# A change to a kernel

A Trainium2 kernel in raw Bass. Each change is traced through the code before it is run; then its result is given, and at the end why.

## The inputs

From the reference program:

~~~python
kernel_name = 'mk_adj_ffn_d2_adj_r2_7f5fae'
~~~

The reference program's inputs, by name, type and shape:

~~~text
x: float32 [4096, 128]
adj: float32 [4096, 4096]
L0_gnn_W: float32 [128, 128]
L0_gnn_B: float32 [128]
L0_ffn_W_ih: float32 [512, 128]
L0_ffn_W_hh: float32 [512, 128]
L0_ffn_b_ih: float32 [512]
L0_ffn_b_hh: float32 [512]
L0_ffn_W_lin: float32 [2, 128]
L0_ffn_b_lin: float32 [2]
L0_ffn_fw_att: float32 [1, 128]
L0_ffn_bw_att: float32 [1, 128]
L1_gnn_neigh_W: float32 [128, 128]
L1_gnn_lin_W: float32 [128, 256]
L1_ffn_ln1_w: float32 [128]
L1_ffn_ln2_w: float32 [128]
L1_ffn_wq: float32 [128, 128]
L1_ffn_wk: float32 [64, 128]
L1_ffn_wv: float32 [64, 128]
L1_ffn_wo: float32 [128, 128]
L1_ffn_router_w: float32 [8, 128]
L1_ffn_w1: float32 [8, 341, 128]
L1_ffn_w2: float32 [8, 128, 341]
L1_ffn_w3: float32 [8, 341, 128]
~~~

## The kernel

This version passes the check below. Parts that the changes do not touch are left out, as marked.

~~~python
import concourse.bass as bass
from concourse import mybir
from contextlib import ExitStack
import numpy as np
F32 = mybir.dt.float32
BF16 = mybir.dt.bfloat16
F16 = mybir.dt.float16
I32 = mybir.dt.int32
ACT = mybir.ActivationFunctionType
ALU = mybir.AluOpType
AX = mybir.AxisListType
RMAX = bass.bass_isa.ReduceOp.max
P = 128
N = 4096
NT = N // P
G = 512
NG = N // G
TPG = G // P
NHEAD, NKV, HD = 4, 2, 32
# ... lines 20 to 25 left out
    def __init__(self, eng, sem, start=0):
        self.eng, self.sem, self.start, self.n = eng, sem, start, 0
# ... lines 28 to 44 left out
    def sb(self, name, shape, dt=F32):
        return self.stack.enter_context(self.nc.sbuf_tensor(f"{self.name}_{name}", shape, dt))
    def ps(self, name, shape, dt=F32):
        return self.stack.enter_context(self.nc.psum_tensor(f"{self.name}_{name}", shape, dt))
    def sem(self, name):
        s = self.nc.alloc_semaphore(f"{self.name}_{name}")
        Phase.used.append(s)
        return s
# ... lines 53 to 86 left out
def normalise(nc, name, T, src, dst, dst_t, rms_weight=None, eps=1e-5, tiles=NT):
    with Phase(nc, name) as ph:
# ... lines 89 to 99 left out
        def _(dve):
# ... lines 101 to 107 left out
            if rms_weight is None:
                nc.vector.tensor_scalar(var[:, :], mv[:, :, 1], eps, None, ALU.add).then_inc(var_ready, 1)
            else:
                s.done(nc.vector.tensor_tensor(tmp[:, :], mv[:, :, 0], mv[:, :, 0], ALU.mult))
                nc.vector.scalar_tensor_tensor(out=var[:, :], in0=mv[:, :, 1], scalar=eps, in1=tmp[:, :],
                                               op0=ALU.add, op1=ALU.add).then_inc(var_ready, 1)
# ... lines 114 to 120 left out
            for t in range(tiles):
                if rms_weight is None:
                    nc.vector.tensor_scalar(dst[:, t, :], src[:, t, :], mv[:, t, 0:1], inv[:, t:t + 1],
                                            ALU.subtract, ALU.mult).then_inc(rows_ready, 1)
# ... lines 125 to 138 left out
        def _(act):
            act.wait_ge(var_ready, 1)
            nc.scalar.activation(root[:, :], var[:, :], ACT.Sqrt).then_inc(root_ready, 1)
            for g in range(tiles // TPG if dst_t is not None else 0):
                act.wait_ge(transposed, g + 1)
                nc.scalar.copy(dst_t[:, g * G:(g + 1) * G], tp[g % 2][:, :]).then_inc(copied, 1)
def load(nc, name, *pairs):
    with Phase(nc, f"load_{name}") as ph:
# ... lines 147 to 149 left out
        def _(sp):
            for dst, src in pairs:
                sp.dma_start(dst, src).then_inc(loaded, 16)
            sp.wait_ge(loaded, 16 * len(pairs))
# ... lines 154 to 183 left out
def neighbour_product(nc, T):
    SB = 4
    NP = NT // SB
    NR = 4
    with Phase(nc, "gnn") as ph:
# ... lines 189 to 198 left out
        units = [(g, p) for g in range(NG) for p in range(NP)]
# ... lines 200 to 230 left out
        def _(act):
            for g in range(NG):
                act.wait_ge(multiplied, (g + 1) * NP)
                nc.scalar.copy(T.agg_t[:, g * G:(g + 1) * G], acc[g % 2][:, :]).then_inc(copied, 1)
        @block.vector
        def _(dve):
            for u, (g, p) in enumerate(units):
                dve.wait_ge(loaded[u % NR], 16 * (u // NR + 1))
                if p == 0:
                    if g >= 2:
                        dve.wait_ge(counted, g - 1)
                    nc.vector.tensor_tensor(dsum[g % 2][:, :, :, :], ring[:, u % NR, :, 0:2, :],
                                            ring[:, u % NR, :, 2:4, :], ALU.add).then_inc(ring_added, 1)
                else:
# ... lines 245 to 248 left out
                    nc.vector.tensor_tensor(pair[:, :, :, :], ring[:, u % NR, :, 0:2, :],
                                            ring[:, u % NR, :, 2:4, :], ALU.add).then_inc(ring_added, 1)
                    dve.wait_ge(ring_added, u + 1)
                    nc.vector.tensor_tensor(dsum[g % 2][:, :, :, :], dsum[g % 2][:, :, :, :], pair[:, :, :, :],
                                            ALU.add).then_inc(summed, 1)
# ... lines 254 to 264 left out
def lstm(nc, T):
# ... lines 266 to 270 left out
    with Phase(nc, "lstm") as ph:
# ... lines 272 to 285 left out
        scale = ph.sb("scale", [P, 2])
# ... lines 287 to 328 left out
        def _(pe):
# ... lines 330 to 335 left out
            def step(n):
                t, i = divmod(n, P)
                def part(w, g, k):
# ... lines 339 to 350 left out
                part(0, 2, 1).then_inc(gates_ready, 1)
                part(0, 3, 1).then_inc(gate_o_ready, 1)
# ... lines 353 to 381 left out
        def _(act):
# ... lines 383 to 386 left out
            def step(n):
                t, i = divmod(n, P)
                act.wait_ge(gates_ready, n + 1)
                nc.scalar.activation(tanhs[:, 0:3], gates[t % 2][:, i, :], ACT.Tanh,
                                     scale=unscale).then_inc(tanhs_ready, 1)
                act.wait_ge(gate_o_ready, n + 1)
                nc.scalar.activation(tanh_o[:, :], gate_o[t % 2][:, i:i + 1], ACT.Tanh,
                                     scale=unscale).then_inc(tanh_o_ready, 1)
                act.wait_ge(c_ready, n + 1)
                nc.scalar.activation(tanh_c, c_twice, ACT.Tanh, scale=0.5).then_inc(tanh_c_ready, 1)
# ... lines 397 to 404 left out
            def beside(v):
# ... lines 406 to 418 left out
                if q is not None and r in (7, 12):
# ... lines 420 to 422 left out
                    nc.scalar.activation(sens[:, q % 2, c], sens[:, q % 2, c], ACT.Exp, scale=-2.0).then_inc(sens_ready, 1)
                t = tile_at(v, 12, 0)
                if t is not None:
                    act.wait_ge(transposed, t + 1)
                    nc.scalar.copy(T.xn_t[:, t * P:(t + 1) * P], tp[:, :]).then_inc(xt_ready, 1)
# ... lines 428 to 434 left out
        def _(dve):
            s = Steps(dve, chain)
            s.mark(nc.vector.tensor_tensor(T.bias_rows[:, 0, :], T.bias_rows[:, 0, :], T.bias_rows[:, 1, :], ALU.add))
            s.sync()
            for g, src in enumerate(GATES):
                cols = slice(src * P, (src + 1) * P)
# ... lines 441 to 445 left out
            nc.vector.tensor_reduce(largest[:, 0:1], wtmp[:, :, :], AX.XY, ALU.max,
                                    apply_absolute_value=True).then_inc(largest_ready, 1)
            dve.wait_ge(largest_of_all, 1)
            s.done(nc.vector.tensor_scalar(scale[:, 0:1].bitcast(I32), largest[:, 1:2].bitcast(I32), 0x7F800000, None,
                                           ALU.bitwise_and))
            s.done(nc.vector.tensor_scalar(scale[:, 0:1], scale[:, 0:1], 2.0 ** -20, None, ALU.max))
            nc.vector.tensor_scalar(scale[:, 1:2], scale[:, 0:1], 2.0 ** -13, None, ALU.mult).then_inc(scale_ready, 1)
            dve.wait_ge(scale_ready, 1)
            s.done(nc.vector.reciprocal(scale[:, 0:1], scale[:, 1:2]))
            for w in (win, bias, wtmp):
                s.mark(nc.vector.tensor_scalar(w[:, :, :], w[:, :, :], scale[:, 0:1], None, ALU.mult))
            s.sync()
            s.done(nc.vector.tensor_copy(wrec[:, 0, :, :], wtmp[:, :, :]))
            s.done(nc.vector.tensor_tensor(wrec[:, 1, :, :], wtmp[:, :, :], wrec[:, 0, :, :], ALU.subtract))
# ... lines 460 to 463 left out
            def step(n):
                dve.wait_ge(tanhs_ready, n + 1)
                dve.wait_ge(c_kept, n + 1)
                nc.vector.scalar_tensor_tensor(out=terms[:, :], in0=tanhs[:, 0:2], scalar=1.0, in1=tanhs[:, 2:4],
                                               op0=ALU.add, op1=ALU.mult, accum_out=c_twice).then_inc(c_ready, 1)
                dve.wait_ge(tanh_c_ready, n + 1)
                dve.wait_ge(tanh_o_ready, n + 1)
                nc.vector.scalar_tensor_tensor(out=h_parts[:, n % NH, 0:1], in0=tanh_o[:, :], scalar=1.0,
                                               in1=tanh_c, op0=ALU.add, op1=ALU.mult).then_inc(high_ready, 1)
                nc.vector.scalar_tensor_tensor(out=T.hid_t[:, n:n + 1], in0=tanh_o[:, :], scalar=1.0,
                                               in1=tanh_c, op0=ALU.add, op1=ALU.mult).then_inc(full_ready, 1)
                dve.wait_ge(full_ready, n + 1)
                dve.wait_ge(high_ready, n + 2)
                nc.vector.tensor_tensor(h_parts[:, n % NH, 1:2], T.hid_t[:, n:n + 1], h_parts[:, n % NH, 0:1],
                                        ALU.subtract).then_inc(low_ready, 1)
                dve.wait_ge(c_ready, n + 1)
                nc.vector.tensor_scalar(tanhs[:, 3:4], c_twice, 0.5, None, ALU.mult).then_inc(c_kept, 1)
            def beside(v):
                r = v % PERIOD
                q = quad_at(v, 0)
                if q is not None and r < NPIECE:
                    c = slice(r * PIECE, min((r + 1) * PIECE, G)) if r != NPIECE - 1 else slice(r * PIECE, G)
# ... lines 486 to 490 left out
                if q is not None and NPIECE <= r < NPIECE + QUAD:
                    j = r - NPIECE
                    c = slice(j * P, (j + 1) * P)
# ... lines 494 to 500 left out
                if t is not None:
                    dve.wait_ge(multiplied, (t + 1) * NT)
                    nc.vector.tensor_tensor(T.x[:, t, :], T.x[:, t, :], acc[t % 2][:, :], ALU.add).then_inc(x_added, 1)
# ... lines 504 to 514 left out
                if t is not None:
# ... lines 516 to 518 left out
                    nc.vector.tensor_scalar(var[:, :], mv[:, 1:2], 1e-5, None, ALU.add).then_inc(var_ready, 1)
# ... lines 520 to 525 left out
                if t is not None:
                    dve.wait_ge(shifted_ready, t + 1)
                    nc.vector.tensor_scalar(inv[0][:, :].bitcast(I32), shifted[:, :], -1.0, FIRST_GUESS, ALU.mult,
                                            ALU.add).then_inc(guess_ready, 1)
                t = tile_at(v, 11, 14)
                if t is not None:
# ... lines 532 to 534 left out
                    nc.vector.tensor_scalar(row[:, :], T.x[:, t, :], mv[:, 0:1], inv[1][:, :], ALU.subtract,
# ... lines 536 to 541 left out
        def _(pool):
# ... lines 543 to 545 left out
            for t in range(NT):
# ... lines 547 to 549 left out
                for k in range(3):
# ... lines 551 to 553 left out
                    s.done(nc.gpsimd.tensor_scalar(left[:, :], left[:, :], -0.5, 1.5, ALU.mult, ALU.add))
# ... lines 555 to 558 left out
def add_sequence_sums(nc, T):
    with Phase(nc, "sums") as ph:
# ... lines 561 to 608 left out
        def _(dve):
# ... lines 610 to 616 left out
            s.mark(nc.vector.tensor_tensor(cols[:, 2:3], cols[:, 0:1], cols[:, 1:2], ALU.subtract))
            nc.vector.tensor_scalar(cols[:, 3:4], cols[:, 0:1], -1.0, None, ALU.mult).then_inc(ready, 1)
            for g in range(NG):
                c = slice(g * G, (g + 1) * G)
                dve.wait_ge(one_ready, g + 1)
                s.done(nc.vector.scalar_tensor_tensor(out=cls[:, :], in0=logit[g % 2][:, 0, :], scalar=blin[:, 0:1],
                                                      in1=one[g % 2][:, :], op0=ALU.add, op1=ALU.is_lt))
# ... lines 624 to 626 left out
                s.done(nc.vector.tensor_tensor_scan(out=inc[:, c], data0=w[:, c], data1=zero[:, :],
                                                    initial=start, op0=ALU.add, op1=ALU.add))
            s.done(nc.vector.tensor_tensor(cols[:, 4:5], inc[:, N - 1:N], cols[:, 1:2], ALU.mult))
            def add_back(g):
                dve.wait_ge(transposed, g + 1)
                o = T.x[:, TPG * g:TPG * (g + 1), :]
                nc.vector.tensor_tensor(o, o, back[g % 2][:, :, :], ALU.add).then_inc(added, 1)
            for g in range(NG):
                c = slice(g * G, (g + 1) * G)
                s.done(nc.vector.scalar_tensor_tensor(out=T.hid_t[:, c], in0=inc[:, c], scalar=cols[:, 2:3],
                                                      in1=T.hid_t[:, c], op0=ALU.mult, op1=ALU.add))
                s.done(nc.vector.scalar_tensor_tensor(out=T.hid_t[:, c], in0=w[:, c], scalar=cols[:, 3:4],
                                                      in1=T.hid_t[:, c], op0=ALU.mult, op1=ALU.add))
                nc.vector.tensor_scalar(T.hid_t[:, c], T.hid_t[:, c], cols[:, 4:5], None,
                                        ALU.add).then_inc(update_ready, 1)
# ... lines 642 to 644 left out
def combine_neighbours(nc, T):
    with Phase(nc, "combine") as ph:
# ... lines 647 to 655 left out
        def _(pe):
            pe.wait_ge(loaded, 16)
            for g in range(NG):
                if g >= 2:
                    pe.wait_ge(added, g - 1)
                for k in range(TPG):
                    c = slice((TPG * g + k) * P, (TPG * g + k + 1) * P)
# ... lines 663 to 666 left out
        def _(dve):
            for g in range(NG):
                dve.wait_ge(multiplied, g + 1)
                for k in range(TPG):
                    t = TPG * g + k
                    last = nc.vector.scalar_tensor_tensor(out=T.x[:, t, :], in0=nb[g % 2][:, k, :],
                                                          scalar=T.deg[:, t:t + 1], in1=T.x[:, t, :],
                                                          op0=ALU.mult, op1=ALU.add)
# ... lines 675 to 677 left out
                nc.vector.tensor_tensor(o, o, own[g % 2][:, :, :], ALU.add).then_inc(added, 1)
def split_heads(nc, T):
    NQ, NK = NHEAD * HD, NKV * HD
    with Phase(nc, "heads") as ph:
# ... lines 682 to 685 left out
        largest = ph.sb("largest", [P, 2])
        largest_of_all = ph.sb("largest_of_all", [P, 2])
        largest_ln = ph.sb("largest_ln", [P, 1])
        unscale = ph.sb("unscale", [P, 2])
        scale = ph.sb("scale", [P, 2])
# ... lines 691 to 697 stand in the diff
        q_turned = [ph.ps(f"q_turned{i}", [P, G]) for i in range(2)]
        k_plain, k_turned = ph.ps("k_plain", [P, G]), ph.ps("k_turned", [P, G])
        vp = [ph.ps(f"vp{i}", [P, TPG, NK]) for i in range(2)]
        w_loaded, ln_loaded, wv_loaded = ph.sem("w_loaded"), ph.sem("ln_loaded"), ph.sem("wv_loaded")
        chain, largest_ready, all_ready, weights_ready = (ph.sem(n) for n in ("chain", "largest_ready", "all_ready", "weights_ready"))
# ... lines 703 to 705 left out
        q_ready, k_ready, ones_ready = ph.sem("q_ready"), ph.sem("k_ready"), ph.sem("ones_ready")
        q_high_ready, q_low_ready = ph.sem("q_high_ready"), ph.sem("q_low_ready")
        k_high_ready, k_low_ready = ph.sem("k_high_ready"), ph.sem("k_low_ready")
        q_high_placed, q_low_placed, k_high_placed, k_low_placed = (
            [ph.sem(f"{n}_placed{i}") for i in range(2)] for n in ("q_high", "q_low", "k_high", "k_low"))
        ks_ready = ph.sem("ks_ready")
        block = ph.block()
        def rows(i):
            return slice(i * HD, (i + 1) * HD)
        @block.sync
        def _(sp):
# ... lines 717 to 719 left out
            def load_tables(g):
# ... lines 721 to 723 left out
                sp.dma_start(cos[g % 2][:, :], T.D["cos"][:, g * G:(g + 1) * G]).then_inc(tables[g % 2], 16)
                sp.dma_start(sin[g % 2][:, :], T.D["sin"][:, g * G:(g + 1) * G]).then_inc(tables[g % 2], 16)
            def place(g):
                c = slice(g * G, (g + 1) * G)
                sp.wait_ge(q_high_ready, g + 1)
# ... lines 729 to 740 stand in the diff
                sp.wait_ge(k_high_placed[i], 16 * NKV * (NG // 2))
                sp.wait_ge(k_low_placed[i], 16 * NKV * (NG // 2))
        @block.tensor
        def _(pe):
            pe.wait_ge(wv_loaded, 16)
            pe.wait_ge(weights_ready, 2)
            for g in range(NG):
# ... lines 748 to 760 left out
                nc.tensor.matmul(k_plain[:, :], wqk[:, 2 * NQ:2 * NQ + 2 * NK], x, start=True, stop=True)
                nc.tensor.matmul(k_turned[:, :], wqk[:, 2 * NQ + 2 * NK:], x, start=True, stop=True).then_inc(k_projected, 1)
        @block.vector
        def _(dve):
            s = Steps(dve, chain)
            dve.wait_ge(w_loaded, 16)
            nc.vector.tensor_reduce(largest[:, 0:1], raw[:, 0:NQ], AX.X, ALU.max, apply_absolute_value=True)
            nc.vector.tensor_reduce(largest[:, 1:2], raw[:, 2 * NQ:2 * NQ + 2 * NK], AX.X, ALU.max,
                                    apply_absolute_value=True).then_inc(largest_ready, 1)
            dve.wait_ge(ln_loaded, 16)
            s.mark(nc.vector.tensor_reduce(largest_ln[:, :], ln[:, :], AX.X, ALU.max, apply_absolute_value=True))
# ... lines 772 to 780 left out
            s.mark(nc.vector.reciprocal(scale[:, :], unscale[:, :]))
            s.mark(nc.vector.scalar_tensor_tensor(out=T.score_unit[:, :], in0=unscale[:, 0:1],
                                                  scalar=float(1.0 / np.sqrt(np.float32(HD))), in1=unscale[:, 1:2],
                                                  op0=ALU.mult, op1=ALU.mult))
            s.sync()
            nc.vector.tensor_scalar(wqk[:, 0:2 * NQ], raw[:, 0:2 * NQ], scale[:, 0:1], None,
                                    ALU.mult).then_inc(weights_ready, 1)
            nc.vector.tensor_scalar(wqk[:, 2 * NQ:], raw[:, 2 * NQ:], scale[:, 1:2], None,
                                    ALU.mult).then_inc(weights_ready, 1)
            def turn(g):
# ... lines 791 to 793 left out
                if g >= 2:
                    dve.wait_ge(q_low_ready, g - 1)
                    dve.wait_ge(q_high_ready, g - 1)
                    dve.wait_ge(q_ready, g - 1)
                nc.vector.tensor_tensor(q[b][:, :], q_plain[b][:, :], cos[b][:, :], ALU.mult)
# ... lines 799 to 808 stand in the diff
                dve.wait_ge(v_ready, g + 1)
                nc.vector.tensor_copy(T.v[:, TPG * g:TPG * (g + 1), :, :],
                                      vp[b][:, :, :].rearrange("p t (k d) -> p t k d", k=NKV)).then_inc(v_stored, 1)
                if g >= 2:
                    dve.wait_ge(q_low_placed[b], 16 * NHEAD * (g // 2))
                    dve.wait_ge(k_low_placed[b], 16 * NKV * (g // 2))
# ... lines 815 to 821 stand in the diff
                    lows(g - 1)
            lows(NG - 1)
        @block.gpsimd
        def _(pool):
            for h in range(NKV):
                nc.gpsimd.memset(T.ks[h][3 * HD:3 * HD + 2, :], MAX_UNIT).then_inc(ks_ready, 1)
            pool.wait_ge(ks_ready, NKV)
# ... lines 829 to 831 left out
            def place_low(g):
                c = slice(g * G, (g + 1) * G)
                pool.wait_ge(k_low_ready, g + 1)
                for h in range(NKV):
                    pool.dma_start(T.ks[h][rows(2), c], k_low[g % 2][rows(2 * h), :]).then_inc(k_low_placed[g % 2], 16)
            for g in range(NG):
                b = g % 2
# ... lines 839 to 845 stand in the diff
        @block.scalar
        def _(act):
            def place_low(g):
                c = slice(g * G, (g + 1) * G)
                act.wait_ge(q_low_ready, g + 1)
                for h in range(NHEAD):
                    act.dma_start(T.qs[h][rows(1), c], q_low[g % 2][rows(h), :]).then_inc(q_low_placed[g % 2], 16)
            for g in range(NG):
                b = g % 2
                c = slice(g * G, (g + 1) * G)
                if g >= 2:
                    act.wait_ge(q_high_placed[b], 16 * 2 * NHEAD * (g // 2))
                    act.wait_ge(k_high_placed[b], 16 * NKV * (g // 2))
# ... lines 859 to 865 stand in the diff
                if g >= 1:
# ... lines 867 to 877 stand in the diff
        scored, reduced, neg_ready = ph.sem("scored"), ph.sem("reduced"), ph.sem("neg_ready")
        high_ready, halves_ready = ph.sem("high_ready"), ph.sem("halves_ready")
# ... lines 880 to 885 stand in the diff
        def _(pe):
            def flatten(g):
                pe.wait_ge(halves_ready, TPG * (g + 1))
                if g >= 1:
                    pe.wait_ge(placed, g)
# ... lines 891 to 893 left out
                                                   T.ident16[:, :])
                last.then_inc(flat_ready, 1)
            for u, (g, k, h, c) in enumerate(units):
                if (k, h, c) == (1, 0, 0) and g >= 1:
                    flatten(g - 1)
# ... lines 899 to 904 stand in the diff
                    last = nc.tensor.matmul(o, T.qs[h][0:K, t * P:(t + 1) * P], T.ks[h // 2][0:K, s * G:(s + 1) * G],
                                            start=True, stop=(s != g))
                    if s == g:
                        last = nc.tensor.matmul(o, T.ident16[:, :], T.future_keys[:, k, :], start=False, stop=True)
                last.then_inc(scored, 1)
            flatten(NG - 1)
        @block.vector
        def _(dve):
            for u, (g, k, h, c) in enumerate(units):
                w = min(2, g + 1 - 2 * c)
                t = g * TPG + k
# ... lines 916 to 923 stand in the diff
                        dve.wait_ge(halves_ready, t - 1)
                    nc.vector.tensor_reduce(neg[:, k % 2, :], part[:, k % 2, :, 0:g // 2 + 1], AX.X, ALU.max,
                                            negate=True).then_inc(neg_ready, 1)
                    dve.wait_ge(neg_ready, t + 1)
                    if g >= 2:
# ... lines 929 to 932 left out
                    nc.vector.scalar_tensor_tensor(out=halves[g % 2][:, k, :, 1], in0=neg[:, k % 2, :],
                                                   scalar=1 / MAX_UNIT, in1=halves[g % 2][:, k, :, 0],
                                                   op0=ALU.mult, op1=ALU.subtract).then_inc(halves_ready, 1)
        @block.gpsimd
        def _(pool):
            def part(i):
                return T.v_parts[:, :, :, i * HD:(i + 1) * HD]
            s = Steps(pool, split)
            s.done(nc.gpsimd.tensor_copy(part(0), T.v[:, :, :, :]))
            s.done(nc.gpsimd.tensor_tensor(T.v[:, :, :, :], T.v[:, :, :, :], part(0), ALU.subtract))
            s.done(nc.gpsimd.tensor_copy(part(1), T.v[:, :, :, :]))
# ... lines 944 to 954 stand in the diff
    NB = 4
    BEHIND = 4
    with Phase(nc, "attend") as ph:
        sc = [ph.ps(f"sc{i}", [P, 2, G]) for i in range(2)]
        heads = [ph.ps(f"heads{h}", [VW, G]) for h in range(NHEAD)]
        exp32 = [T.xn_t[:, i * 2 * G:(i + 1) * 2 * G].rearrange("p (k q) -> p k q", k=2) for i in range(NB)]
        high = [ph.sb(f"high{i}", [P, 2, G], F16) for i in range(NB)]
        low = [ph.sb(f"low{i}", [P, 2, G], F16) for i in range(NB)]
# ... lines 963 to 966 left out
        scored, exps_ready, multiplied = ph.sem("scored"), ph.sem("exps_ready"), ph.sem("multiplied")
# ... lines 968 to 971 left out
        units = [(g, 2 * pair, h) for g in range(NG) for pair in range(2 * (g + 1)) for h in range(NHEAD)]
        first_of = [units.index((g, 0, 0)) for g in range(NG)] + [len(units)]
        def queries(u):
            g, tile, h = units[u]
            return slice(2 * P if tile == TPG * g + 2 else 0, G)
# ... lines 977 to 982 left out
        def _(sp):
            sp.wait_ge(wo_zeroed, 1)
            for part in range(3):
                sp.dma_start(wo[part * HD:(part + 1) * HD, :, 0:P],
                             T.D["wo"].rearrange("(h d) o -> d h o", d=HD)).then_inc(loaded, 16)
        @block.tensor
        def _(pe):
            def score(u):
                g, tile, h = units[u]
# ... lines 992 to 994 left out
                for k in range(2):
                    o = sc[u % 2][:, k, c]
                    last = nc.tensor.matmul(o, T.ks[h // 2][0:K, (tile + k) * P:(tile + k + 1) * P],
                                            T.qs[h][0:K, g * G + c.start:(g + 1) * G],
# ... lines 999 to 1002 left out
                last.then_inc(scored, 1)
            def multiply(u):
                g, tile, h = units[u]
# ... lines 1006 to 1009 left out
                for k in range(2):
                    values = T.v_parts[:, tile + k, h // 2, :]
                    for part in (high, low):
                        last = nc.tensor.matmul(heads[h][:, c], values, part[u % NB][:, k, c],
                                                start=(tile == 0 and k == 0 and part is high),
                                                stop=True, skip_group_check=True)
                last.then_inc(multiplied, 1)
            def project(g, k):
                if g * TPG + k >= 2:
                    pe.wait_ge(added, g * TPG + k - 1)
                for h in range(NHEAD):
                    o = sc[k % 2][:, h // 2, (h % 2) * (P + 1):(h % 2 + 1) * (P + 1)]
# ... lines 1022 to 1025 left out
            for u in range(len(units)):
# ... lines 1027 to 1040 left out
            for u in range(len(units) - BEHIND, len(units)):
# ... lines 1042 to 1046 left out
        def _(act):
            unit = act.alloc_register("score_unit")
            act.reg_load(unit, T.score_unit[0:1, 0:1].bitcast(I32))
            def heads_away(g):
# ... lines 1051 to 1053 left out
                for h in range(NHEAD):
                    nc.scalar.copy(ot[:, h, :], heads[h][:, :]).then_inc(heads_out, 1)
            for u in range(len(units)):
                c = queries(u)
                act.wait_ge(scored, u + 1)
                if u >= NB:
                    act.wait_ge(low_ready, u - NB + 1)
                exp = nc.scalar.activation(exp32[u % NB][:, :, c], sc[u % 2][:, :, c], ACT.Exp, bias=PROB_SHIFT,
                                           scale=unit)
                if u % 2:
                    if u >= NB:
                        act.wait_ge(multiplied, u - NB + 1)
                    exp = nc.scalar.activation(high[u % NB][:, :, c], sc[u % 2][:, :, c], ACT.Exp, bias=PROB_SHIFT,
                                               scale=unit)
# ... lines 1068 to 1078 left out
        def _(dve):
            def add_tile(g, k):
                t = TPG * g + k
                dve.wait_ge(projected, t + 1)
                s2 = sc[k % 2][:, :, 0:2 * (P + 1)].rearrange("p a (b c) -> p a b c", b=2)
# ... lines 1084 to 1088 left out
                for h in range(NHEAD):
                    ins = nc.vector.scalar_tensor_tensor(out=T.xn[:, t, :], in0=s2[:, h // 2, h % 2, 0:P],
                                                         scalar=inv[:, k % 2, h:h + 1], in1=T.xn[:, t, :],
                                                         op0=ALU.mult, op1=ALU.add)
# ... lines 1093 to 1096 left out
            for u in range(len(units)):
# ... lines 1098 to 1104 left out
                nc.vector.tensor_tensor(low[u % NB][:, :, c], exp32[u % NB][:, :, c], high[u % NB][:, :, c],
                                        ALU.subtract).then_inc(low_ready, 1)
# ... lines 1107 to 1113 left out
def route(nc, T):
    with Phase(nc, "route") as ph:
# ... lines 1116 to 1125 left out
        high16 = ph.sb("high16", [P, NT, NE], F16)
# ... lines 1127 to 1134 left out
        def _(sp):
# ... lines 1136 to 1138 left out
            for c, (h0, hn) in enumerate(HCH):
# ... lines 1140 to 1158 left out
        def _(act):
            act.wait_ge(less_max_ready, 1)
            nc.scalar.activation(e[:, :, :], logits[:, :, :], ACT.Exp).then_inc(exps_ready, 1)
            for g in range(NG):
                act.wait_ge(transposed, g + 1)
                act.wait_ge(route_zeroed, 1)
                nc.scalar.copy(T.route_t[0:2 * NE, g * G:(g + 1) * G], back[g % 2][:, :]).then_inc(copied, 1)
        @block.vector
        def _(dve):
# ... lines 1168 to 1172 left out
            s.mark(nc.vector.tensor_reduce(T.largest[:, 0:1], T.xn_t[:, 0:N], AX.X, ALU.max,
                                           apply_absolute_value=True))
            for j, (w, w_loaded) in enumerate(((T.w1, w1_loaded), (T.w3, w3_loaded))):
                dve.wait_ge(w_loaded, 16)
                s.mark(nc.vector.tensor_reduce(T.largest[:, 1 + j:2 + j], w[:, :, :], AX.XY, ALU.max,
# ... lines 1178 to 1180 left out
            s.done(nc.vector.tensor_reduce(neg[:, :], logits[:, :, :], AX.X, ALU.max, negate=True))
            nc.vector.tensor_tensor(logits[:, :, :], logits[:, :, :], wide(neg[:, :]), ALU.add).then_inc(less_max_ready, 1)
            dve.wait_ge(exps_ready, 1)
            s.done(nc.vector.tensor_reduce(s1[:, :], e[:, :, :], AX.X, ALU.add))
# ... lines 1185 to 1191 left out
            s.mark(nc.vector.tensor_tensor(s1[:, :], top[:, :, 0], top[:, :, 1], ALU.add))
            s.sync()
            s.done(nc.vector.tensor_scalar(s1[:, :], s1[:, :], 1e-9, None, ALU.add))
# ... lines 1195 to 1210 left out
            nc.vector.scalar_tensor_tensor(out=parts[:, :, 1, :], in0=hot[:, 0, :, :], scalar=ROUTE_SCALE,
                                           in1=high16[:, :, :], op0=ALU.mult, op1=ALU.subtract).then_inc(weights_ready, 1)
def experts(nc, T, out):
    NC = len(HCH)
    FIRST_AND_OTHERS = (slice(0, 1), slice(1, NE))
    with Phase(nc, "experts") as ph:
        w13 = ph.sb("w13", [P, 2, 2, NE, HID], F16)
        f = [ph.sb(f"f{i}", [P, 2, G], F16) for i in range(2)]
        sel = ph.sb("sel", [P, NE, P], F16)
        top = ph.sb("top", [P, 3])
        scale = ph.sb("scale", [P, 2])
# ... lines 1222 to 1247 left out
        def _(pe):
# ... lines 1249 to 1251 left out
            def ups(g, b, e):
# ... lines 1253 to 1259 left out
                for c, (h0, hn) in enumerate(HCH):
                    u = NC * e + c
                    pe.wait_ge(hidden_ready, LEAD + g * (NE * NC) + u - 1)
                    for j in range(2):
                        for n, (wp, fp) in enumerate(((0, 0), (0, 1), (1, 0))):
# ... lines 1265 to 1267 left out
            def downs(g, e):
                pe.wait_ge(scaled_ready, LEAD + g * NE + e - 1)
                for c, (h0, hn) in enumerate(HCH):
# ... lines 1271 to 1293 left out
        def _(act):
            lead(act, weight_ready, silu_ready, f_high)
            def high_of_f(g, b):
                nc.scalar.activation(f[b][:, 0, :], T.xn_t[:, bass.ds(g * G, G)], ACT.Copy,
                                     scale=scale[:, 0:1]).then_inc(f_high, 1)
            act.wait_ge(scale_ready, 1)
            high_of_f(0, 0)
            for which in FIRST_AND_OTHERS:
                for j, w in enumerate((T.w1, T.w3)):
                    nc.scalar.activation(w13[:, j, 0, which, :], w[:, which, :], ACT.Copy,
                                         scale=scale[:, 1:2]).then_inc(w_high, 1)
            with act.Fori(0, NG // 2) as gg:
                for b in range(2):
                    g = gg * 2 + b
                    for e in range(NE):
# ... lines 1309 to 1313 left out
                        nc.scalar.copy(weight[e % 2][:, :], spread[:, :]).then_inc(weight_ready, 1)
                        for c, (h0, hn) in enumerate(HCH):
# ... lines 1316 to 1318 left out
                            nc.scalar.activation(act_out[u % 2][0:hn, :], up[u % 2][0][0:hn, :],
                                                 ACT.Silu, scale=unscale[0:hn, 2:3]).then_inc(silu_ready, 1)
        @block.vector
        def _(dve):
# ... lines 1323 to 1332 left out
            s.mark(nc.vector.reciprocal(scale[:, :], unscale[:, 0:2]))
            s.sync()
            nc.vector.tensor_scalar(top[:, 0:1], top[:, 0:1], 1.0, None, ALU.mult).then_inc(scale_ready, 1)
            def low_of_f(g, b):
                dve.wait_ge(f_high, LEAD + g + 1)
                nc.vector.scalar_tensor_tensor(out=f[b][:, 1, :], in0=T.xn_t[:, bass.ds(g * G, G)], scalar=scale[:, 0:1],
                                               in1=f[b][:, 0, :], op0=ALU.mult, op1=ALU.subtract).then_inc(f_low, 1)
            def add_group(g):
                o = T.x[:, bass.ds(g * TPG, TPG), :].rearrange("p t c -> p (t c)")
                n = T.xn[:, bass.ds(g * TPG, TPG), :].rearrange("p t c -> p (t c)")
                nc.vector.tensor_tensor(o, o, n, ALU.add).then_inc(summed, 1)
                dve.wait_ge(summed, g + 1)
                dve.wait_ge(back_ready, LEAD + g + 1)
                nc.vector.tensor_tensor(o, o, back[:, :, :].rearrange("p t c -> p (t c)"), ALU.add).then_inc(added, 1)
            low_of_f(0, 0)
            for n, which in enumerate(FIRST_AND_OTHERS):
                for j, w in enumerate((T.w1, T.w3)):
                    dve.wait_ge(w_high, 2 * n + j + 1)
                    nc.vector.scalar_tensor_tensor(out=w13[:, j, 1, which, :], in0=w[:, which, :], scalar=scale[:, 1:2],
                                                   in1=w13[:, j, 0, which, :], op0=ALU.mult,
                                                   op1=ALU.subtract).then_inc(w_low, 1)
            with dve.Fori(0, NG // 2) as gg:
                for b in range(2):
# ... lines 1356 to 1362 left out
                    for e in range(NE):
                        if e == 3:
                            low_of_f(g + 1, 1 - b)
                        for c, (h0, hn) in enumerate(HCH):
# ... lines 1367 to 1380 left out
        def _(pool):
# ... lines 1382 to 1385 left out
            for part in range(2):
                pool.wait_ge(sel_ready, part + 1)
                nc.gpsimd.affine_select(out=sel[:, :, :], in_=sel[:, :, :], compare_op=ALU.not_equal,
                                        fill=1 / ROUTE_SCALE, base=-part * NE, pattern=[[-1, NE], [0, P]],
                                        channel_multiplier=1).then_inc(sel_ready, 1)
            pool.wait_ge(zeroed, 1)
            with pool.Fori(0, NG) as g:
                for e in range(NE):
# ... lines 1394 to 1396 left out
                    if e == 0:
                        nc.gpsimd.tensor_tensor(total[0][:, :], zero[:, :], scaled[0][:, :],
                                                ALU.add).then_inc(total_ready, 1)
                    else:
                        pool.wait_ge(total_ready, LEAD + g * NE + e)
                        nc.gpsimd.tensor_tensor(total[e % 2][:, :], total[(e - 1) % 2][:, :], scaled[e % 2][:, :],
                                                ALU.add).then_inc(total_ready, 1)
# ... lines 1404 to 1423 left out
def program(nc, D, out):
    T = Tensors()
    Phase.used.clear()
    with ExitStack() as ctx:
        def sb(name, shape, dt=F32):
            return ctx.enter_context(nc.sbuf_tensor(name, shape, dt))
        T.x = sb("x", [P, NT, P])
        T.xn = sb("xn", [P, NT, P])
        T.xn_t = sb("xn_t", [P, N + G])
        T.ident = sb("ident", [P, P])
        T.ones = sb("ones", [P, P])
        T.tiny = sb("tiny", [P, 1])
        T.D = D
# ... lines 1437 to 1464 left out
        with ExitStack() as third:
            def sb3(name, shape, dt=F32):
                return third.enter_context(nc.sbuf_tensor(name, shape, dt))
            with ExitStack() as fourth:
                T.h1 = fourth.enter_context(nc.sbuf_tensor("h1", [P, NT, P], F32))
                T.ln_w = fourth.enter_context(nc.sbuf_tensor("ln_w", [P, P], F32))
                load(nc, "ln1", (T.ln_w[:, :], D["ln1"].broadcast_to([P, P])))
# ... lines 1472 to 1477 stand in the diff
            T.past_queries = sb3("past_queries", [P, TPG, G], BF16)
            with ExitStack() as till_attend:
                T.v = till_attend.enter_context(nc.sbuf_tensor("v", [P, NT, NKV, HD], F32))
                split_heads(nc, T)
                T.future_keys = till_attend.enter_context(nc.sbuf_tensor("future_keys", [P, TPG, G], BF16))
# ... lines 1483 to 1485 left out
        with ExitStack() as fifth:
            T.route_t = fifth.enter_context(nc.sbuf_tensor("route_t", [P, N], F16))
# ... lines 1488 to 1497 left out
def rope_tables():
    inv = 1.0 / 10000.0 ** (np.arange(0, HD, 2, dtype=np.float32) / HD)
    freqs = np.outer(np.arange(N, dtype=np.float32), inv)
    emb = np.concatenate([freqs, freqs], axis=-1)
    cos, sin = np.cos(emb).T, np.sin(emb).T
    sign = np.where(np.arange(HD) < HD // 2, -1.0, 1.0).astype(np.float32)[:, None]
    return np.tile(cos, (P // HD, 1)), np.tile(sin * sign, (P // HD, 1))
def adjacency_blocks(adj):
    return np.ascontiguousarray(adj.reshape(NT, P, NT, P).transpose(0, 3, 2, 1)).reshape(NT, P, NT * P)
def layouts(inputs):
# ... lines 1508 to 1510 left out
    cos, sin = rope_tables()
    heads = np.concatenate([a["L1_ffn_wq"], a["L1_ffn_wk"]]).reshape(NHEAD + NKV, HD, P)
    swapped = np.concatenate([heads[:, HD // 2:], heads[:, :HD // 2]], axis=1)
    twice = lambda w: np.repeat(w, 2, axis=0)
    wqk = np.concatenate([heads[:NHEAD], swapped[:NHEAD], twice(heads[NHEAD:]), twice(swapped[NHEAD:])])
    return {
# ... lines 1517 to 1524 left out
        "cos": cos, "sin": sin, "router_w": t(a["L1_ffn_router_w"]),
# ... lines 1526 to 1538 left out
~~~

## The check

Each version is built for the chip and then run in the instruction-level simulator with its race detector on. The run must end, and the outputs must be finite and agree with the reference within bounds. A version can fail by a data race, a semaphore race, a deadlock, NaN or inf, wrong values, a read of memory that it has not written, or a refusal by the build. The simulator fills memory that was never written with NaN and refuses most reads of bytes that still belong to an earlier tile.

## Change 1, to the kernel above

~~~diff
--- before.py
+++ after.py
@@ -691,7 +691,10 @@
         cos = [ph.sb(f"cos{i}", [P, G]) for i in range(2)]
         sin = [ph.sb(f"sin{i}", [P, G]) for i in range(2)]
         q, qs = ([ph.sb(f"{n}{i}", [P, G]) for i in range(2)] for n in ("q", "qs"))
-        k, ks = ([ph.sb(f"{n}{i}", [P, G]) for i in range(2)] for n in ("k", "ks"))
+        k, ks = ([ph.sb(f"{n}{i}", [P, G]) for i in range(m)] for n, m in (("k", 3), ("ks", 2)))
+        d = ph.sb("d", [P, G])
+        d_high, d_low = ph.sb("d_high", [P, G], F16), ph.sb("d_low", [P, G], F16)
+        d_ready, d_high_ready, d_low_ready, d_placed = (ph.sem(n) for n in ("d_ready", "d_high_ready", "d_low_ready", "d_placed"))
         q_high, q_low = ([ph.sb(f"{n}{i}", [P, G], F16) for i in range(2)] for n in ("q_high", "q_low"))
         k_high, k_low = ([ph.sb(f"{n}{i}", [P, G], F16) for i in range(2)] for n in ("k_high", "k_low"))
         q_plain = [ph.ps(f"q_plain{i}", [P, G]) for i in range(2)]
@@ -729,12 +732,21 @@
                 for h in range(NHEAD):
                     for i in (0, 2):
                         sp.dma_start(T.qs[h][rows(i), c], q_high[g % 2][rows(h), :]).then_inc(q_high_placed[g % 2], 16)
+            def place_difference(p):
+                c = slice(p * G, (p + 1) * G)
+                sp.wait_ge(d_low_ready, p + 1)
+                for h in range(NKV):
+                    sp.dma_start(T.kd[h][0:2 * HD, c], d_high[2 * h * HD:2 * (h + 1) * HD, :]).then_inc(d_placed, 16)
+                    sp.dma_start(T.kd[h][rows(2), c], d_low[rows(2 * h), :]).then_inc(d_placed, 16)
             load_tables(0)
             load_tables(1)
             for g in range(NG):
                 if g + 2 < NG:
                     load_tables(g + 2)
                 place(g)
+                if g % 2 == 0 and 1 <= g // 2 <= NPAIR:
+                    place_difference(g // 2 - 1)
+            sp.wait_ge(d_placed, 16 * 2 * NKV * NPAIR)
             for i in range(2):
                 sp.wait_ge(q_high_placed[i], 16 * 2 * NHEAD * (NG // 2))
                 sp.wait_ge(q_low_placed[i], 16 * NHEAD * (NG // 2))
@@ -799,10 +811,12 @@
                 nc.vector.tensor_tensor(qs[b][:, :], q_turned[b][:, :], sin[b][:, :], ALU.mult).then_inc(q_turned_by, 1)
                 dve.wait_ge(k_projected, g + 1)
                 if g >= 2:
-                    dve.wait_ge(k_low_ready, g - 1)
-                    dve.wait_ge(k_high_ready, g - 1)
                     dve.wait_ge(k_ready, g - 1)
-                nc.vector.tensor_tensor(k[b][:, :], k_plain[:, :], cos[b][:, :], ALU.mult)
+                if g >= 3:
+                    dve.wait_ge(k_low_ready, g - 2)
+                    dve.wait_ge(k_high_ready, g - 2)
+                    dve.wait_ge(d_ready, min((g - 1) // 2, NPAIR))
+                nc.vector.tensor_tensor(k[g % 3][:, :], k_plain[:, :], cos[b][:, :], ALU.mult)
                 nc.vector.tensor_tensor(ks[b][:, :], k_turned[:, :], sin[b][:, :], ALU.mult).then_inc(k_turned_by, 1)
             def lows(g):
                 b = g % 2
@@ -815,7 +829,16 @@
                 dve.wait_ge(q_high_ready, g + 1)
                 nc.vector.tensor_tensor(q_low[b][:, :], q[b][:, :], q_high[b][:, :], ALU.subtract).then_inc(q_low_ready, 1)
                 dve.wait_ge(k_high_ready, g + 1)
-                nc.vector.tensor_tensor(k_low[b][:, :], k[b][:, :], k_high[b][:, :], ALU.subtract).then_inc(k_low_ready, 1)
+                nc.vector.tensor_tensor(k_low[b][:, :], k[g % 3][:, :], k_high[b][:, :], ALU.subtract).then_inc(k_low_ready, 1)
+                p = g // 2
+                if b and p < NPAIR:
+                    if p >= 1:
+                        dve.wait_ge(d_placed, 16 * 2 * NKV * p)
+                    nc.vector.tensor_tensor(d[:, :], k[(g - 1) % 3][:, :], k[g % 3][:, :], ALU.subtract).then_inc(d_ready, 1)
+                    dve.wait_ge(d_ready, p + 1)
+                    nc.vector.tensor_copy(d_high[:, :], d[:, :]).then_inc(d_high_ready, 1)
+                    dve.wait_ge(d_high_ready, p + 1)
+                    nc.vector.tensor_tensor(d_low[:, :], d[:, :], d_high[:, :], ALU.subtract).then_inc(d_low_ready, 1)
             for g in range(NG):
                 turn(g)
                 if g >= 1:
@@ -839,7 +862,7 @@
                 pool.wait_ge(q_turned_by, g + 1)
                 nc.gpsimd.tensor_tensor(q[b][:, :], q[b][:, :], qs[b][:, :], ALU.add).then_inc(q_ready, 1)
                 pool.wait_ge(k_turned_by, g + 1)
-                nc.gpsimd.tensor_tensor(k[b][:, :], k[b][:, :], ks[b][:, :], ALU.add).then_inc(k_ready, 1)
+                nc.gpsimd.tensor_tensor(k[g % 3][:, :], k[g % 3][:, :], ks[b][:, :], ALU.add).then_inc(k_ready, 1)
                 if g >= 1:
                     place_low(g - 1)
             place_low(NG - 1)
@@ -859,7 +882,7 @@
                 act.wait_ge(q_ready, g + 1)
                 nc.scalar.copy(q_high[b][:, :], q[b][:, :]).then_inc(q_high_ready, 1)
                 act.wait_ge(k_ready, g + 1)
-                nc.scalar.copy(k_high[b][:, :], k[b][:, :]).then_inc(k_high_ready, 1)
+                nc.scalar.copy(k_high[b][:, :], k[g % 3][:, :]).then_inc(k_high_ready, 1)
                 act.wait_ge(k_high_ready, g + 1)
                 for h in range(NKV):
                     act.dma_start(T.ks[h][0:2 * HD, c], k_high[b][2 * h * HD:2 * (h + 1) * HD, :]).then_inc(k_high_placed[b], 16)
@@ -867,11 +890,15 @@
                     place_low(g - 1)
             place_low(NG - 1)
 MAX_UNIT = 2.0 ** 15
+NPAIR = (NG - 1) // 2
+LOWEST = -3e38
 def row_maxima(nc, T):
     K = 3 * HD
     with Phase(nc, "maxima") as ph:
         sc = [ph.ps(f"sc{i}", [P, 2, G]) for i in range(3)]
         flat = ph.ps("flat", [2, NHEAD, G], F16)
+        more = [ph.sb(f"more{i}", [P, G]) for i in range(3)]
+        more_ready = ph.sem("more_ready")
         part = ph.sb("part", [P, 2, NHEAD, NG // 2])
         neg = ph.sb("neg", [P, 2, NHEAD])
         halves = [ph.sb(f"halves{i}", [P, TPG, NHEAD, 2], F16) for i in range(2)]
@@ -880,6 +907,7 @@
         flat_ready, placed, split = ph.sem("flat_ready"), ph.sem("placed"), ph.sem("split")
         block = ph.block()
         units = [(g, k, h, c) for g in range(NG) for k in range(TPG) for h in range(NHEAD) for c in range(g // 2 + 1)]
+        doubled = [2 * c + 1 < g for g, k, h, c in units]
         tiles_done = [sum(NHEAD * (g // 2 + 1) * TPG for g in range(t // TPG)) + NHEAD * (t // TPG // 2 + 1) * (t % TPG + 1)
                       for t in range(NT)]
         @block.tensor
@@ -899,6 +927,13 @@
                 if u >= 3:
                     pe.wait_ge(reduced, u - 2)
                 t = g * TPG + k
+                if doubled[u]:
+                    nc.tensor.matmul(sc[u % 3][:, 0, :], T.qs[h][0:K, t * P:(t + 1) * P], T.kd[h // 2][0:K, c * G:(c + 1) * G],
+                                     start=True, stop=True)
+                    nc.tensor.matmul(sc[u % 3][:, 1, :], T.qs[h][0:K, t * P:(t + 1) * P],
+                                     T.ks[h // 2][0:K, (2 * c + 1) * G:(2 * c + 2) * G],
+                                     start=True, stop=True).then_inc(scored, 1)
+                    continue
                 for j in range(min(2, g + 1 - 2 * c)):
                     s = 2 * c + j
                     o = sc[u % 3][:, j, :]
@@ -916,8 +951,14 @@
                 if h == 0 and c == 0 and t >= 2:
                     dve.wait_ge(neg_ready, t - 1)
                 dve.wait_ge(scored, u + 1)
-                nc.vector.reduce_max(part[:, k % 2, h, c:c + 1], sc[u % 3][:, 0:w, :].rearrange("p a s -> p (a s)"),
-                                     AX.X).then_inc(reduced, 1)
+                if doubled[u]:
+                    dve.wait_ge(more_ready, sum(doubled[:u + 1]))
+                    m = more[(sum(doubled[:u + 1]) - 1) % 3][:, :]
+                    nc.vector.tensor_tensor_reduce(out=m, in0=m, in1=sc[u % 3][:, 1, :], scale=1.0, scalar=LOWEST, op0=ALU.add, op1=ALU.max,
+                                                   accum_out=part[:, k % 2, h, c:c + 1]).then_inc(reduced, 1)
+                else:
+                    nc.vector.reduce_max(part[:, k % 2, h, c:c + 1], sc[u % 3][:, 0:w, :].rearrange("p a s -> p (a s)"),
+                                         AX.X).then_inc(reduced, 1)
                 if h == NHEAD - 1 and c == g // 2:
                     dve.wait_ge(reduced, tiles_done[t])
                     if t >= 2:
@@ -944,11 +985,22 @@
             s.done(nc.gpsimd.tensor_tensor(part(2), T.v[:, :, :, :], part(1), ALU.subtract))
         @block.scalar
         def _(act):
-            for g in range(NG):
+            def place(g):
                 act.wait_ge(flat_ready, g + 1)
                 for h in range(NHEAD):
                     last = nc.scalar.copy(T.qs[h][3 * HD:3 * HD + 2, g * G:(g + 1) * G], flat[:, h, :])
                 last.then_inc(placed, 1)
+            pairs = [u for u in range(len(units)) if doubled[u]]
+            for n, u in enumerate(pairs):
+                g, k, h, c = units[u]
+                if (k, h, c) == (2, 0, 0):
+                    for before in (range(g) if g == 2 else (g - 1,)):
+                        place(before)
+                act.wait_ge(scored, u + 1)
+                if n >= 3:
+                    act.wait_ge(reduced, pairs[n - 3] + 1)
+                nc.scalar.activation(more[n % 3][:, :], sc[u % 3][:, 0, :], ACT.Relu).then_inc(more_ready, 1)
+            place(NG - 1)
 def attend(nc, T):
     PROB_SHIFT = 8.0
     K = 3 * HD + 2
@@ -1472,6 +1524,7 @@
                 normalise(nc, "rms1", T, T.xn, T.h1, T.xn_t, rms_weight=T.ln_w, eps=1e-6)
             T.qs = [sb3(f"qs{h}", [P, N], F16) for h in range(NHEAD)]
             T.ks = [sb3(f"ks{h}", [P, N], F16) for h in range(NKV)]
+            T.kd = [sb3(f"kd{h}", [P, NPAIR * G], F16) for h in range(NKV)]
             T.score_unit = sb3("score_unit", [P, 1])
             T.v_parts = sb3("v_parts", [P, NT, NKV, VW], BF16)
             T.ident16 = sb3("ident16", [P, P], F16)
~~~

### Trace

1. Hunks in order.
 - `split_heads` buffers: `k` grows to three slots; new `d`, `d_high`, `d_low` and four semaphores.
 - Sync engine: `place_difference(p)` with four DMAs into `T.kd`, called at even g, plus a final wait on `d_placed`.
 - `turn`: waits regrouped, `k[b]` becomes `k[g % 3]`.
 - `lows`: `k[g % 3]`, plus three difference instructions on odd g.
 - GpSimd add and ScalarE copy: index `g % 3`.
 - `row_maxima`: `NPAIR`, `LOWEST`, `more` (three slots), `more_ready`, list `doubled`.
 - TensorE: for doubled units, one matmul into each half of `sc[u % 3]`.
 - VectorE: `tensor_tensor_reduce` for doubled units.
 - ScalarE: the flat copy loop becomes `place(g)`, interleaved with Relu work on doubled units.
 - `program`: `T.kd`, two tensors of [P, NPAIR * G] F16.

2. Constants: N = 4096, G = 512, so NG = 8, TPG = 4 and NPAIR = (8 - 1) // 2 = 3. `doubled` needs 2c + 1 < g. At g = 7, c is 0, 1 or 2, so `kd` columns 0 to 1535 suffice. At g = 2, c = 0 only. At g = 0 and g = 1 nothing is doubled.

3. Does rotating `k` over three slots lose an ordering? `turn(g)` overwrites the slot of g - 3. It waits `k_low_ready` and `k_high_ready` for g - 2, which is the count through group g - 3, and `d_ready` for min((g - 1) // 2, 3). Group g - 3 belongs to pair (g - 3) // 2, whose count is (g - 1) // 2. At g = 3 the need is 1, issued by `lows(1)` in trip 2. At g = 5 it is 2, from `lows(3)` in trip 4. At g = 7 it is 3, from `lows(5)` in trip 6. Each producer stands earlier in VectorE's stream, so no wait is ahead of its producer. `lows(g)` runs after `turn(g + 1)`, and g - 1, g and g + 1 are three distinct slots. Closed.

4. Is `k_high[b]` still protected after `turn` drops `k_low_ready, g - 1`? ScalarE writes it for g after `k_ready` reaches g + 1. GpSimd issues that add in its trip g, after `place_low(g - 2)` at the end of trip g - 1, and that call has `pool.wait_ge(k_low_ready, g - 1)`. The semaphore chain therefore survives through GpSimd. `ks[b]` keeps `dve.wait_ge(k_ready, g - 1)`. Closed.

5. Difference buffers. `d` waits for `d_placed` at 64p before reuse. Each pair issues 2 * NKV = 4 DMAs of 16, so 64 is the full count, and pair p's DMAs need `d_low_ready, p + 1`, which comes after that wait. No foreign increments can fill the count. `d` is read only after `k_high_ready, g + 1`, and ScalarE posts that after `k_ready, g + 1`. The copy and the subtraction wait on `d_ready` and `d_high_ready`, so the same-engine read-after-write that the Trainium skill warns of on the VectorE page (DRAIN section) is covered by semaphores.

6. Can the sync engine and VectorE block each other here? `place_difference(0)` is at g = 2, after `load_tables(4)`. It needs `lows(1)`, which VectorE runs after `turn(2)`, whose tables were requested at sync trip 0. `lows(3)` follows `turn(4)` and needs `d_placed` 64, which sync trip 2 issues. `lows(5)` follows `turn(6)` and needs 128, from sync trip 4. The waits inside `load_tables` are left out, but the printed order shows no cycle. The final wait is 16 * 2 * 2 * 3 = 192, which is twelve DMAs.

7. `kd` contents: rows 0 to 63 come from `d_high` and rows 64 to 95 from `d_low`, for all 1536 columns. The matmul reads rows 0:K with K = 96. Every byte read was written in the earlier phase, whose sync engine waited for 192. The value identity is max(a, b) = b + relu(a - b), with d = k[even] - k[odd] and the odd group in `sc[..., 1, :]`; this matches. The scale bound that decides F16 overflow of `d_high` is left out.

8. `row_maxima`, VectorE: the operands of `tensor_tensor_reduce` are `more` in SBUF and one PSUM tensor, within the limit of one PSUM tensor input. `more_ready` is waited at the running count of doubled units. The slot index is that count less 1, mod 3, equal to ScalarE's n % 3. ScalarE's rewrite waits `reduced, pairs[n - 3] + 1`. TensorE's rewrite of `sc` waits `reduced, u - 2`, which implies that ScalarE's read is done. No race is seen in these accesses.

9. Does the new order on ScalarE still serve TensorE's flatten calls? TensorE has `if (k, h, c) == (1, 0, 0) and g >= 1: flatten(g - 1)`, and flatten has `if g >= 1: pe.wait_ge(placed, g)`. By hand:
 - Units of g = 0: 4 tiles * 4 heads * 1 = 16, u = 0 to 15. g = 1: u = 16 to 31. g = 2 has c = 0 and 1, so 8 units per tile: tile k = 0 is u = 32 to 39, tile k = 1 starts at u = 40, tile k = 2 at u = 48.
 - At g = 1, k = 1 (u = 20), TensorE runs `flatten(0)`, which has no `placed` wait. `flat_ready` becomes 1.
 - At u = 40, which is (2, 1, 0, 0), TensorE first runs `flatten(1)`, which waits for `placed` to reach 1.

10. Who raises `placed` to 1? Only `place(0)` on ScalarE. In the new loop it is reached when `(k, h, c) == (2, 0, 0)`, with `range(g) if g == 2`, that is at pair u = 48. The pairs before it are u = 32, 34, 36, 38 (k = 0) and u = 40, 42, 44, 46 (k = 1).
 - ScalarE handles 32, 34, 36 and 38. The fourth, n = 3, waits `reduced, 33`, which VectorE supplies.
 - At pair u = 40 its condition is false, so it runs `act.wait_ge(scored, 41)`.
 - `scored` is at 40, because unit 40's matmuls stand after `flatten(1)` in TensorE's stream.

11. Can another engine break the tie? `placed` is incremented only in `place`, and `scored` only by TensorE after flatten. VectorE stops at `dve.wait_ge(scored, 41)` for unit 40. GpSimd only splits `T.v`. TensorE waits for `placed` >= 1, held at 0; ScalarE waits for `scored` >= 41, held at 40. The previous ScalarE loop placed group 0 as soon as `flat_ready` reached 1, independent of `scored`. The left-out lines of flatten sit between its wait and its increment, and cannot raise `placed`. This is a cycle on every schedule.

12. Would later groups cycle too? At g = 3, `flatten(2)` waits `placed` 2, which g = 2's tile k = 2 would have supplied through place(0) and place(1). Only the first placement is too late.

13. Space: `kd` adds 6144 bytes per partition, the heads phase 6144 more (`k` 2048, `d` 2048, F16 pair 2048), and the maxima phase 6144. The total cannot be formed from the printed lines. No race, unwritten read or illegal operand was found before the maxima phase. The certain fault is the cycle between `flatten(1)` and `place(0)`, met at unit 40 of `row_maxima`. The forecast is a hang.

Verdict before the run: it deadlocks (chance of passing: 3 in 100).

### Result

The version deadlocked.

~~~text
DeadlockException: Deadlock detected!
simulate(): machine quiescent with 40 timeline(s) still parked — deadlock:
  core 0 I-150691: parked on SemWait { wait: SyncWait { sync_type: semaphore, id: 156, ant_name: Some("maxima_placed"), wait_mode: sem_ge_imm, wait_value: Some(1), wait_reg: None }, receive_overhead_ns: 29 }
~~~

## Trying a fix

Step 10 found this fault. The parked wait on `maxima_placed` for 1 is `pe.wait_ge(placed, g)` in `flatten(1)`, before unit 40; `place(0)` first stands at pair unit 48. It must precede ScalarE's `scored` wait for 41. Later groups already place in time.

~~~diff
--- before.py
+++ after.py
@@ -991,10 +991,10 @@
                     last = nc.scalar.copy(T.qs[h][3 * HD:3 * HD + 2, g * G:(g + 1) * G], flat[:, h, :])
                 last.then_inc(placed, 1)
+            place(0)
             pairs = [u for u in range(len(units)) if doubled[u]]
             for n, u in enumerate(pairs):
                 g, k, h, c = units[u]
                 if (k, h, c) == (2, 0, 0):
-                    for before in (range(g) if g == 2 else (g - 1,)):
-                        place(before)
+                    place(g - 1)
                 act.wait_ge(scored, u + 1)
                 if n >= 3:
~~~

`place(0)` needs only `flatten(0)`, which stands before unit 20, ahead of every doubled unit. `flatten(1)` then finds `placed` at 1, and each later `flatten(g - 1)` needs a placement made at tile 2 of group g - 1. Every group is still placed once, and no memory is added. The remaining risk is a fault the hang hid: the never-completed reduction path, values in `d_high`, or a race report. Chance of passing: 77 in 100.

The patched version passed the check.

The pass confirms that the early `place(0)` removes the cycle and that no second fault shows in this check; the patched version was not run on a chip. The patch cures the fault and gives up no overlap, because the first doubled unit, 32, follows `flatten(0)` in TensorE's stream. The forecast's "never-completed reduction path" is too strong: the doubled units 32, 34, 36 and 38 could be reduced before the hang.

## Why change 1 failed

The rule is read from the code: an engine's stream cannot pass an unmet wait, so a handoff must stand before any wait for work that the peer does only after receiving it. Before the change, ScalarE's loop waited only for `flat_ready`, never for `scored`.

A chip would hang too, since the waits are real semaphore waits; not run there. The Trainium skill's hang page lists unsatisfiable semaphore waits as a cause.

The trace in hindsight. The forecast before the run, a hang, was right. Steps 9 to 11 decided it and hold.

Step 11 rested partly on the unprinted lines of `flatten`; the wait that the message names fits its reading. Step 6 left the waits of `load_tables` open, step 7 the F16 range of `d_high`, and step 13 the space total. The failing build reached the simulator, so its space sufficed. The patched version, with the same buffers and difference arithmetic, passed, which settles the first two for the check's inputs.

To carry over. When a handoff loop is merged into another loop on the same engine, find the first unit at which the peer waits for each handoff. Then check that the handoff is issued before any wait for the result of that unit or of a later one.
